# A change to a kernel

A Trainium2 kernel in raw Bass. Each change is traced through the code before it is run; then its result is given, and at the end why.

## The inputs

The reference program's inputs, by name, type and shape:

~~~text
x: float32 [64, 64, 256]
ctx_2048: float32 [64, 64, 256]
L0_attn_w_qkv: float32 [3072, 256]
L0_attn_w_o: float32 [256, 2048]
L0_attn_qn_g: float32 [128]
L0_attn_qn_b: float32 [128]
L0_attn_kn_g: float32 [128]
L0_attn_kn_b: float32 [128]
L0_ffn_W_base: float32 [256, 256]
L0_ffn_b_base: float32 [256]
L0_ffn_router_W: float32 [8, 256]
L0_ffn_A: float32 [8, 16, 256]
L0_ffn_Bw: float32 [8, 256, 16]
L1_attn_Wqkv_w: float32 [288, 256]
L1_attn_Wqkv_b: float32 [288]
L1_attn_out_w: float32 [256, 256]
L1_attn_out_b: float32 [256]
L1_xattn_q_w: float32 [256, 2048]
L1_xattn_q_b: float32 [2048]
L1_xattn_k_w: float32 [256, 2048]
L1_xattn_k_b: float32 [2048]
L1_xattn_v_w: float32 [256, 2048]
L1_xattn_v_b: float32 [2048]
L1_xattn_ki_w: float32 [256, 2048]
L1_xattn_ki_b: float32 [2048]
L1_xattn_vi_w: float32 [256, 2048]
L1_xattn_vi_b: float32 [2048]
L1_xattn_o_w: float32 [2048, 256]
L1_xattn_o_b: float32 [256]
L1_xattn_nq_s: float32 [2048]
L1_xattn_nkt_s: float32 [2048]
L1_xattn_nki_s: float32 [2048]
L1_ffn_w_gate_up: float32 [1408, 256]
L1_ffn_w_down: float32 [256, 704]
~~~

## The kernel

This version passes the check below. Parts that the changes do not touch are left out, as marked.

~~~python
from contextlib import ExitStack
import numpy as np
import concourse.bass as bass
from concourse import mybir
from concourse.alu_op_type import AluOpType as ALU
F32 = mybir.dt.float32
F16 = mybir.dt.float16
BF16 = mybir.dt.bfloat16
ACT = mybir.ActivationFunctionType
AX = mybir.AxisListType.X
P = 128
TILES = 32
SEQ = 64
DM = 256
KC = DM // P
# ... lines 16 to 27 left out
def wait_used(eng, sem, t, buffers, per_tile=1, last=0):
    if isinstance(t, int) and t < buffers:
        return
    eng.wait_ge(sem, (t - buffers) * per_tile + (last or per_tile))
# ... lines 32 to 153 left out
        sb = lambda n, s, t: ctx.enter_context(nc.sbuf_tensor(n + tag, s, t))
# ... lines 155 to 215 left out
class Attend:
    def __init__(self, m, ctx, sem, tag, ps, w_out, v_cols):
        nc, self.m, self.ps, self.w_out, self.v_cols = m.nc, m, ps, w_out, v_cols
        sb = lambda n, s, t=F32: ctx.enter_context(nc.sbuf_tensor(tag + n, s, t))
# ... lines 220 to 233 left out
        self.e_ready = sem("e_ready")
# ... lines 235 to 239 left out
        self.pv_ready, self.pv_count = sem("pv_ready"), 2
# ... lines 241 to 256 left out
    def exponential(self, act, t, scales=(1.0,)):
# ... lines 258 to 262 left out
        last.then_inc(self.e_ready, 1)
    def denominator(self, dve, ch, t):
        dve.wait_ge(self.e_ready, t + 1)
# ... lines 266 to 279 left out
    def copy_transposed(self, act, t):
        act.wait_ge(self.ptr_ready, t + 1)
        wait_used(act, self.pv_ready, t, 1, self.pv_count)
        act.copy(self.pt[:, :, :], self.ptp).then_inc(self.pt_ready, 1)
    def values(self, pe, t, p, r):
        if r == 0:
            pe.wait_ge(self.pt_ready, t + 1)
            pe.wait_ge(self.v_ready, self.v_count * (t + 1))
            wait_used(pe, self.ol_ready, t, 1, 2)
        else:
            pe.wait_ge(self.ol_ready, 2 * t + 1)
        halves = [(b, slice(b * SEQ, (b + 1) * SEQ)) for b in range(2)]
        if self.v_cols < HEADS * HD:
            for j in range(2):
                g = 2 * r + j
                for b, rows in halves:
                    last = pe.matmul(self.ob[:, b, 4 * j:4 * j + 4, :], self.v[rows, p, g * HD:(g + 1) * HD],
                                     self.pt[rows, 2 * g:2 * g + 2, :].rearrange("p k (h s) -> p (k h) s", s=SEQ),
                                     start=True, stop=True)
        else:
            for j in range(8):
                h = 8 * r + j
                for b, rows in halves:
                    last = pe.matmul(self.ob[:, b, j, :], self.v[rows, p, h * HD:(h + 1) * HD],
                                     self.pt[rows, h // 2, (h % 2) * SEQ:(h % 2 + 1) * SEQ], start=True, stop=True)
        last.then_inc(self.pv_ready, 1)
    def high(self, act, t, r):
        act.wait_ge(self.pv_ready, 2 * t + 1 + r)
# ... lines 308 to 332 left out
def attention_gqa(m):
    nc, d = m.nc, m.d
    with ExitStack() as ctx:
        sb = lambda n, s, t=F32: ctx.enter_context(nc.sbuf_tensor("a0_" + n, s, t))
# ... lines 337 to 442 left out
        def _(act):
# ... lines 444 to 451 left out
            def value(t, p):
                act.wait_ge(vp_ready, t + 1)
                wait_used(act, at_.pv_ready, t, 2, 2)
# ... lines 455 to 502 left out
        def _(dve):
# ... lines 504 to 551 left out
            def step(t, p, has_next):
# ... lines 553 to 564 left out
                wait_used(dve, at_.e_ready, t, 1)
# ... lines 566 to 600 left out
        def _(pe):
# ... lines 602 to 676 left out
            def step(t, p, has_next):
# ... lines 678 to 692 left out
                if before:
                    pe.wait_ge(vq_ready, t + 1)
                    at_.values(pe, t - 1, 1 - p, 0)
# ... lines 696 to 698 left out
                if before:
                    at_.project(pe, t - 1, 0)
                    at_.values(pe, t - 1, 1 - p, 1)
# ... lines 702 to 709 left out
            for r in range(2):
                at_.values(pe, t, p, r)
                at_.project(pe, t, r, True)
EXPERTS, RANK, LORA_SCALE = 8, 16, 2.0
def ffn_lora(m):
    nc, d = m.nc, m.d
    H1 = EXPERTS * RANK
    with ExitStack() as ctx:
        sb = lambda n, s, t=F32: ctx.enter_context(nc.sbuf_tensor("f0_" + n, s, t))
# ... lines 719 to 731 left out
        first = sb("first", [P, 1])
# ... lines 733 to 781 left out
        def _(dve):
            ch = Chain(dve, chain, 2, 5, 1)
            def route(t, p):
# ... lines 785 to 788 left out
                ch.link(dve.reduce_max(first[:, :], cand[:, :], AX))
                ch.link(dve.tensor_scalar(pick[:, :], cand[:, :], first[:, :], LORA_SCALE / WS, ALU.is_equal, ALU.mult))
# ... lines 791 to 809 left out
                ln.low(dve, 0, 0)
                dve.wait_ge(const_in, 32)
            def step(t, p, has_next):
                ch.tile(t)
                if started(t):
                    low(t - 1, p - 1)
                if has_next:
                    ln.low(dve, t + 1, (p + 1) % 2)
                if further(t):
                    ln.stats(dve, ch, t + 2, p % 2)
                route(t, p)
                if further(t):
                    ln.normalise(dve, t + 2, p % 2)
                if started(t):
                    add(t - 1, (p - 1) % 4)
            over_tiles(dve, head, step, 4)
            low(TILES - 1, 3)
            add(TILES - 1, 3)
        @block.tensor
        def _(pe):
            def projections(t, p):
                pe.wait_ge(ln.xl_ready, t + 1)
                wait_used(pe, h_ready, t, 2)
                for c in range(KC):
                    last = mm3(pe, a_ps(p), ln.operand(p % 2, c), (wa[0][:, c], wa[1][:, c]), c == 0, c == KC - 1)
                last.then_inc(a_ready, 1)
                wait_used(pe, x_done, t, 4)
                for c in range(KC):
                    last = mm3(pe, y_ps(p), ln.operand(p % 2, c), (wb[0][:, c], wb[1][:, c]), c == 0, False)
                last.then_inc(base_ready, 1)
            def transpose_h(t, p):
                pe.wait_ge(h_ready, t + 1)
                wait_used(pe, hl_ready, t, 1)
                pe.transpose(ht_ps, hm[:, p % 2], m.ident[:, :]).then_inc(ht_ready, 1)
            def expert(t, p):
                pe.wait_ge(hl_ready, t + 1)
                mm3(pe, y_ps(p), (hh[:, p % 2], hl[:, p % 2]), (wB[0][:, :], wB[1][:, :]), False, True).then_inc(y_ready, 1)
            def head():
                ln.transpose(pe, 0, 0)
                ln.transpose(pe, 1, 1)
                projections(0, 0)
            def step(t, p, has_next):
                if started(t):
                    expert(t - 1, (p - 1) % 4)
                if has_next:
                    projections(t + 1, (p + 1) % 4)
                transpose_h(t, p)
                if further(t):
                    ln.transpose(pe, t + 2, p % 2)
            over_tiles(pe, head, step, 4)
            expert(TILES - 1, 3)
XH = 8
XT = SEQ // XH
XU = 2 * XH
XG = 4
VC = XT + 1
ES = 8
XL = XU + 4
def attention_features(m):
    nc, d = m.nc, m.d
    with ExitStack() as ctx:
        sb = lambda n, s, t=F32: ctx.enter_context(nc.sbuf_tensor("x0_" + n, s, t))
        sem = ctx.enter_context(Semaphores(nc, "x0_"))
        ps = ctx.enter_context(nc.psum_tensor("x0_ps", [P, 8, 512], F32))
        ln = LayerNorm(m, ctx, sem, "x0", ps[:, 0, :])
        q_rows = nc.dram_tensor("x0_q_rows", (2, P, 4, DM), F16).ap()
        k_rows = nc.dram_tensor("x0_k_rows", (2, P, 4, DM), F16).ap()
        one_row = sb("one_row", [P, 1])
        fourth = sb("fourth", [P, 2, DM], F16)
        nident = sb("nident", [P, P], F16)
        xhl = sb("xhl", [P, 2, 2, DM], F16)
        chl = sb("chl", [P, 2, 2, DM], F16)
        cf = sb("cf", [P, 2, DM])
        vt = sb("vt", [P, 2, KC, XU, VC])
        q = sb("q", [P, 4, XG, DM], F16)
        k = sb("k", [P, 4, XG, DM], F16)
        mx = sb("mx", [P, 2, 2 * XU], F16)
        shift = sb("shift", [XU, 2, P], F16)
        e = sb("e", [P, ES, KC, DM])
        o = sb("o", [P, 2, XG, DM])
# ... lines 890 to 895 stand in the diff
        c_in, v_in, q_out, k_out, q_in, k_in, shift_in = (
            [sem(f"{n}{i}") for i in range(2)] for n in ("c_in", "v_in", "q_out", "k_out", "q_in", "k_in", "shift_in"))
        chain, xhi_ready, xs_ready, chi_ready, clo_ready = sem("chain"), sem("xhi_ready"), sem("xs_ready"), sem("chi_ready"), sem("clo_ready")
        s1_ready, mx_ready, nm_ready, shift_ready = sem("s1_ready"), sem("mx_ready"), sem("nm_ready"), sem("shift_ready")
        s2_ready, e_ready, pv_ready, o_ready, fin_ready, x_done = (
            sem(n) for n in ("s2_ready", "e_ready", "pv_ready", "o_ready", "fin_ready", "x_done"))
        den_in, rec_ready, rec_in, inv_ready, res_ready = (
            sem(n) for n in ("den_in", "rec_ready", "rec_in", "inv_ready", "res_ready"))
        s1_ps = lambda u: ps[:, u % 4, :].rearrange("p (c n) -> p c n", n=DM)
        s2_ps = lambda u: ps[:, 4 + u % 2, :]
        o_ps = ps[:, 6, :].rearrange("p (g n) -> p g n", n=DM)
        fin_ps = ps[:, 7, :].rearrange("p (i n) -> p i n", n=DM)
        nm_ps = ps[0:XU, 7, 0:P]
        within = lambda t, ahead: not (isinstance(t, int) and t + ahead >= TILES)
        started = lambda t: not (isinstance(t, int) and t < 1)
        block = ctx.enter_context(nc.Block())
        @block.sync
        def _(sp):
            sp.dma_start(one_row[:, :], d["x0_one"]).then_inc(const_in, 16)
            sp.dma_start(gather[:, :, :], d["x0_gather"]).then_inc(const_in, 16)
            def load_context(t, p):
                wait_used(sp, clo_ready, t, 2)
                sp.dma_start(cf[:, p % 2], dram_tile(d["ctx"], t)).then_inc(c_in[p % 2], 16)
            def load_values(t, p):
                wait_used(sp, pv_ready, t, 2, XG)
                sp.dma_start(vt[:, p % 2].rearrange("p c u v -> p (c u v)"), dram_tile(d["ctx_v"], t)).then_inc(v_in[p % 2], 16)
            def rows_out(t, p):
                s = p % 2
                sp.wait_ge(xs_ready, t + 1)
                sp.dma_start(q_rows[s, :, 0:2, :], xhl[:, s]).then_inc(q_out[s], 16)
                sp.dma_start(q_rows[s, :, 2, :], xhl[:, s, 0]).then_inc(q_out[s], 16)
                sp.wait_ge(clo_ready, t + 1)
                sp.dma_start(k_rows[s, :, 1:3, :], chl[:, s]).then_inc(k_out[s], 16)
                sp.dma_start(k_rows[s, :, 0, :], chl[:, s, 0]).then_inc(k_out[s], 16)
            def rows_in(t, p):
                s, b = p % 2, p % 4
                wait_used(sp, s2_ready, t, 4, XU)
                sp.wait_ge(q_out[s], (t - s) * 16 + 32)
                sp.dma_start(q[:, b], q_rows[s].rearrange("(g r) a n -> (r a) g n", g=XG)).then_inc(q_in[s], 16)
                sp.wait_ge(k_out[s], (t - s) * 16 + 32)
                sp.dma_start(k[:, b], k_rows[s].rearrange("(g r) a n -> (r a) g n", g=XG)).then_inc(k_in[s], 16)
            def shift_rows(t, p, r):
                sp.wait_ge(shift_ready, 2 * t + r + 1)
                sp.dma_start(q[3:P:32, p % 4, 2 * r:2 * r + 2, :], shift[:, r]).then_inc(shift_in[r], 16)
# ... lines 940 to 948 stand in the diff
                load_values(0, 0)
                sp.wait_ge(fourth_set, 2)
                for s in range(2):
                    sp.dma_start(q_rows[s, :, 3, :], fourth[:, 0]).then_inc(fourth_out, 16)
                    sp.dma_start(k_rows[s, :, 3, :], fourth[:, 1]).then_inc(fourth_out, 16)
                sp.wait_ge(fourth_out, 64)
                rows_out(0, 0)
                rows_out(1, 1)
                rows_in(0, 0)
                rows_in(1, 1)
                load_context(2, 2)
                shift_rows(0, 0, 0)
            def step(t, p, has_next):
                shift_rows(t, p, 1)
                if within(t, 2):
                    rows_out(t + 2, p + 2)
                if within(t, 3):
                    load_context(t + 3, p + 3)
                if has_next:
                    load_values(t + 1, p + 1)
                if started(t):
                    sums_out(t - 1, p - 1)
# ... lines 971 to 982 stand in the diff
            def split_context(t, p):
                s = p % 2
                pool.wait_ge(c_in[s], (t - s) * 8 + 16)
                if not (isinstance(t, int) and t < 2):
                    pool.wait_ge(k_in[s], (t - s) * 8)
                pool.tensor_tensor(chl[:, s, 0], cf[:, s], m.ones2[:, :], ALU.mult).then_inc(chi_ready, 1)
                pool.wait_ge(chi_ready, t + 1)
                pool.tensor_tensor(chl[:, s, 1], cf[:, s], chl[:, s, 0], ALU.subtract).then_inc(clo_ready, 1)
            def split_x(t, p):
                s = p % 2
                pool.wait_ge(ln.xn_ready, t + 1)
                if not (isinstance(t, int) and t < 2):
                    pool.wait_ge(q_in[s], (t - s) * 8)
                pool.tensor_tensor(xhl[:, s, 0], ln.xn[:, s], m.ones2[:, :], ALU.mult).then_inc(xhi_ready, 1)
                pool.wait_ge(xhi_ready, t + 1)
                pool.tensor_tensor(xhl[:, s, 1], ln.xn[:, s], xhl[:, s, 0], ALU.subtract).then_inc(xs_ready, 1)
            def add(t):
                pool.wait_ge(res_ready, t + 1)
                x = m.x_all[:, at(t), :]
                pool.tensor_tensor(x, x, res[:, :], ALU.add).then_inc(x_done, 1)
            def head():
                ln.pool(pool)
                split_x(0, 0)
                split_context(0, 0)
                ln.pool_step(pool, 1, 1)
                split_x(1, 1)
                split_context(1, 1)
                ln.pool_step(pool, 2, 0)
                split_x(2, 2)
                split_context(2, 2)
            def step(t, p, has_next):
                if within(t, 3):
                    ln.pool_step(pool, t + 3, (p + 3) % 2)
                    split_x(t + 3, p + 3)
                    split_context(t + 3, p + 3)
                if started(t):
                    add(t - 1)
            over_tiles(pool, head, step, 4)
            add(TILES - 1)
        @block.scalar
        def _(act):
            def shifts(t, r):
                act.wait_ge(nm_ready, 2 * t + r + 1)
                wait_used(act, shift_in[r], t, 1, 16)
# ... lines 1027 to 1036 stand in the diff
                shifts(0, 0)
            def step(t, p, has_next):
                first = isinstance(t, int) and t == 0
                for u in range(XU):
                    act.wait_ge(s2_ready, XU * t + u + 1)
                    if u % XG == 0 and not (first and u < ES):
                        act.wait_ge(pv_ready, XG * t + (u - ES) // XG + 1)
                    act.activation(e[:, u % ES].rearrange("p c n -> p (c n)"), s2_ps(u), ACT.Exp,
# ... lines 1045 to 1057 stand in the diff
            inverse_out(TILES - 1)
        @block.vector
        def _(dve):
            ch = Chain(dve, chain, 3, 1)
            def normalise(t, s):
                if not (isinstance(t, int) and t < 2):
                    dve.wait_ge(xs_ready, t - 1)
                ln.normalise(dve, t, s)
            def maximum(t, p, u):
                dve.wait_ge(s1_ready, XU * t + u + 1)
                if u == 0:
                    wait_used(dve, nm_ready, t, 2, 2)
                g, jj = divmod(u, 4)
# ... lines 1071 to 1076 stand in the diff
                dve.wait_ge(inv_ready, t + 1)
                wait_used(dve, x_done, t, 1)
# ... lines 1079 to 1084 stand in the diff
                dve.tensor_scalar(nident[:, :], m.ident[:, :], -1.0, None, ALU.mult).then_inc(zeroed, 1)
                for t in range(3):
                    ln.stats(dve, ch, t, t % 2)
                    normalise(t, t % 2)
                for u in range(XL):
                    maximum(u // XU, u // XU, u % XU)
            def step(t, p, has_next):
                ch.tile(t)
                for u in range(XU):
                    over, v = divmod(u + 4, XU)
                    if within(t, 1 + over):
                        maximum(t + 1 + over, p + 1 + over, v)
                    if u == 5 and started(t):
                        reciprocals(t - 1)
                    if u == 7 and within(t, 3):
# ... lines 1100 to 1106 stand in the diff
            divide(TILES - 1)
        @block.tensor
        def _(pe):
            def rows(u):
                g, jj = divmod(u, 4)
                return g, slice(32 * jj, 32 * jj + 32)
            def wait_scores(t, p, u):
                if u == 0:
                    pe.wait_ge(q_in[p % 2], (t - p % 2) * 8 + 16)
                    pe.wait_ge(k_in[p % 2], (t - p % 2) * 8 + 16)
                if not (isinstance(t, int) and XU * t + u < 4):
                    pe.wait_ge(mx_ready, XU * t + u - 3)
            def wait_shifted(t, p, u):
                if u % 8 == 0:
                    pe.wait_ge(shift_in[u // 8], 16 * t + 16)
                if not (isinstance(t, int) and XU * t + u < 2):
                    pe.wait_ge(e_ready, XU * t + u - 1)
            def scores(p, u, c):
                g, r = rows(u)
                return pe.matmul(s1_ps(u)[:, c], q[r, p % 4, g, c * P:(c + 1) * P], k[r, p % 4, g], start=True, stop=True)
            def shifted_scores(p, u, c):
                g, r = rows(u)
                return pe.matmul(s2_ps(u)[:, c * DM:(c + 1) * DM], k[r, p % 4, g, c * P:(c + 1) * P], q[r, p % 4, g],
                                 start=True, stop=True)
            def both_scores(t1, p1, u1, t2, p2, u2):
                wait_scores(t1, p1, u1)
                wait_shifted(t2, p2, u2)
                scores(p1, u1, 0)
                shifted_scores(p2, u2, 0)
                scores(p1, u1, 1).then_inc(s1_ready, 1)
                shifted_scores(p2, u2, 1).then_inc(s2_ready, 1)
            def only_scores(t, p, u):
                wait_scores(t, p, u)
                scores(p, u, 0)
                scores(p, u, 1).then_inc(s1_ready, 1)
            def only_shifted(t, p, u):
# ... lines 1143 to 1161 stand in the diff
                    pe.wait_ge(shift_ready, 2 * t + 1)
                    wait_used(pe, res_ready, t, 2)
# ... lines 1164 to 1178 stand in the diff
                for u in range(XL - XU):
                    only_scores(1, 1, u)
                for u in range(2):
                    only_shifted(0, 0, u)
            def step(t, p, has_next):
                for u in range(XU):
                    if u == 0:
                        minus_maxima(t, p, 1)
                    if u == 8 and has_next:
                        minus_maxima(t + 1, p + 1, 0)
                    ahead, v = divmod(u + 4, XU)
                    after, w = divmod(u + 2, XU)
                    if within(t, 1 + ahead) and within(t, after):
# ... lines 1192 to 1206 stand in the diff
    with ExitStack() as ctx:
        n_all = sum(src.shape[1] for src, _ in jobs)
        stage = ctx.enter_context(nc.sbuf_tensor(f"bstage{tag}", [1, n_all], F32))
        sem = ctx.enter_context(Semaphores(nc, tag))
        loaded, zeroed, high_done = sem("b_loaded"), sem("b_zeroed"), sem("b_high")
        starts = [sum(src.shape[1] for src, _ in jobs[:i]) for i in range(len(jobs))]
        block = ctx.enter_context(nc.Block())
        @block.sync
        def _(sp):
            for (src, rows), s in zip(jobs, starts):
                sp.dma_start(stage[0:1, s:s + src.shape[1]], src).then_inc(loaded, 16)
            sp.wait_ge(loaded, 16 * len(jobs))
        @block.scalar
        def _(act):
            act.wait_ge(loaded, 16 * len(jobs))
            act.wait_ge(zeroed, len(jobs))
            for (src, rows), s in zip(jobs, starts):
                act.activation(rows[0:1, :], stage[0:1, s:s + src.shape[1]], ACT.Copy, scale=WS).then_inc(high_done, 1)
        @block.vector
        def _(dve):
            for _, rows in jobs:
                dve.memset(rows, 0.0).then_inc(zeroed, 1)
            for i, ((src, rows), s) in enumerate(zip(jobs, starts)):
                dve.wait_ge(high_done, i + 1)
                dve.scalar_tensor_tensor(rows[32:33, :], stage[0:1, s:s + src.shape[1]], WS, rows[0:1, :],
                                         ALU.mult, ALU.subtract)
def attention_cross(m, x1_w):
    nc, d = m.nc, m.d
    NI = HEADS * HD
    with ExitStack() as ctx:
        sb = lambda n, s, t=F32: ctx.enter_context(nc.sbuf_tensor("x1_" + n, s, t))
        sem = ctx.enter_context(Semaphores(nc, "x1_"))
        ps = ctx.enter_context(nc.psum_tensor("x1_ps", [P, 8, 512], F32))
        parts = [x1_w[:, i].rearrange("p t n -> p (t n)") for i in range(2)]
        wq, wk, wv = [[a[:, j * KC * NI:(j + 1) * KC * NI].rearrange("p (c n) -> p c n", c=KC) for a in parts]
                      for j in range(3)]
        wo = [a[:, 3 * KC * NI:] for a in parts]
        bq, bk = (sb(n, [P, NI], F16) for n in ("bq", "bk"))
        bias_rows(m, [(d["x1_bq"], bq[:, :]), (d["x1_bk"], bk[:, :])], "x1")
        ln = LayerNorm(m, ctx, sem, "x1", ps[:, 0, :])
        at_ = Attend(m, ctx, sem, "x1", ps, wo, NI)
        cf = sb("cf", [P, 2, KC, P])
        chi = sb("chi", [P, 2, KC, P], F16)
        clo = sb("clo", [P, 2, KC, P], F16)
        qs = sb("qs", [P, 2, HEADS])
        qk_scale = sb("qk_scale", [P, HEADS])
        bv = sb("bv", [P, HEADS])
        bo = sb("bo", [P, DM])
        q = sb("q", [P, HEADS, P])
        k = sb("k", [P, HEADS, P])
        sq = sb("sq", [P, 4, 512])
        sum4 = sb("sum4", [P, 512])
        sum2 = sb("sum2", [P, 2, P])
        sums = sb("sums", [P, 2, P])
        var = sb("var", [P, 3])
        rms = sb("rms", [P, 3])
        rkd = sb("rkd", [P, P])
        rkb = sb("rkb", [P, P])
        bvh_ready, bvl_ready, bvo_ready, bo_set = (sem(n) for n in ("bvh_ready", "bvl_ready", "bvo_ready", "bo_set"))
        const_in, scale_set, ctx_in = sem("const_in"), sem("scale_set"), [sem(f"ctx_in{i}") for i in range(2)]
        chain = sem("chain")
        chi_ready, clo_ready, proj_ready = sem("chi_ready"), sem("clo_ready"), sem("proj_ready")
        act_left, dve_left = sem("act_left"), sem("dve_left")
        sum4_ready, sum2_ready, sums_ready = sem("sum4_ready"), sem("sum2_ready"), sem("sums_ready")
        ss_ready, var_ready, rms_ready, rkd_ready = sem("ss_ready"), sem("var_ready"), sem("rms_ready"), sem("rkd_ready")
        rkp_ready, rkb_ready = sem("rkp_ready"), sem("rkb_ready")
        at_.v_ready, at_.v_count = act_left, 12
        bv_high, bv_low = (a[:, :, :, :].rearrange("p r h s -> p (r h) s") for a in (at_.oh, at_.ol))
        bank = lambda e: (e + 1) % 4
        further = lambda t: not (isinstance(t, int) and t + 2 >= TILES)
        block = ctx.enter_context(nc.Block())
        @block.sync
        def _(sp):
            sp.dma_start(qs[:, :, :], d["x1_scales"]).then_inc(const_in, 16)
            sp.dma_start(bo[:, :], d["x1_bo"].to_broadcast([P, DM])).then_inc(const_in, 16)
            sp.dma_start(bv[:, :], d["x1_bv"]).then_inc(const_in, 16)
            def load_context(t, p):
                wait_used(sp, clo_ready, t, 2)
                sp.dma_start(cf[:, p].rearrange("p c s -> p (c s)"), dram_tile(d["ctx_t"], t)).then_inc(ctx_in[p], 16)
            load_context(0, 0)
# ... lines 1287 to 1295 left out
        def _(pool):
# ... lines 1297 to 1315 left out
            def factors(t):
                pool.wait_ge(var_ready, t + 1)
                wait_used(pool, at_.e_ready, t, 1)
# ... lines 1319 to 1346 left out
        def _(act):
# ... lines 1348 to 1355 left out
            def value(t, p, g):
                act.wait_ge(proj_ready, 12 * t + 8 + g + 1)
                wait_used(act, at_.pv_ready, t, 2, 2)
# ... lines 1359 to 1397 left out
        def _(dve):
# ... lines 1399 to 1431 left out
            def step(t, p, has_next):
# ... lines 1433 to 1438 left out
                wait_used(dve, at_.e_ready, t, 1)
# ... lines 1440 to 1474 left out
        def _(pe):
# ... lines 1476 to 1518 left out
            def scores(t):
# ... lines 1520 to 1522 left out
                for h in range(HEADS):
                    for b in range(2):
                        tok = slice(b * SEQ, (b + 1) * SEQ)
                        rows = slice(h % 2 * SEQ, (h % 2 + 1) * SEQ)
                        last = pe.matmul(at_.sc[rows, h // 2 * 2 + b, :], q[:, h, tok], k[:, h, tok], start=True, stop=True)
# ... lines 1528 to 1537 left out
            def step(t, p, has_next):
# ... lines 1539 to 1552 left out
                if before:
                    at_.values(pe, t - 1, 1 - p, 0)
                if has_next:
                    front(t + 1, 1 - p, range(2, 4))
                if before:
                    at_.project(pe, t - 1, 0)
                    at_.values(pe, t - 1, 1 - p, 1)
# ... lines 1560 to 1570 left out
            for r in range(2):
                at_.values(pe, t, p, r)
# ... lines 1573 to 1575 left out
def attention_mqa(m, x1_w):
    nc, d = m.nc, m.d
    with ExitStack() as ctx:
        sb = lambda n, s, t=F32: ctx.enter_context(nc.sbuf_tensor("a1_" + n, s, t))
# ... lines 1580 to 1611 left out
        sc_ready, mx_ready, s_ready, e_ready, den_ready, rden_ready = (
            sem(n) for n in ("sc_ready", "mx_ready", "s_ready", "e_ready", "den_ready", "rden_ready"))
        ptr_ready, pt_ready, pv_ready, o_ready, ot_ready, oh_ready, ol_ready = (
            sem(n) for n in ("ptr_ready", "pt_ready", "pv_ready", "o_ready", "ot_ready", "oh_ready", "ol_ready"))
# ... lines 1616 to 1621 left out
        o_ps = ps[:, 6:8, 0:P]
# ... lines 1623 to 1661 left out
        def _(act):
# ... lines 1663 to 1669 left out
            def copy_transposed(t):
                act.wait_ge(ptr_ready, t + 1)
                wait_used(act, pv_ready, t, 1)
                act.copy(pt[:, :, :], ptp).then_inc(pt_ready, 1)
            def exponential(t):
# ... lines 1675 to 1677 left out
                act.activation(e[:, :, :], s[:, :, :], ACT.Exp, scale=AD ** -0.5).then_inc(e_ready, 1)
# ... lines 1679 to 1702 left out
        def _(dve):
            ch = Chain(dve, chain, 2, 1, 1)
            def values(t, p):
                dve.wait_ge(qk_ready, t + 1)
                wait_used(dve, pv_ready, t, 2)
                dve.scalar_tensor_tensor(v[:, p, :], proj[:, 3 * P:3 * P + AD], 1.0 / WS, v_bias[:, :],
                                         ALU.mult, ALU.add).then_inc(v_ready, 1)
            def maximum(t):
# ... lines 1711 to 1713 left out
                wait_used(dve, e_ready, t, 1)
                dve.tensor_tensor(s[:, :, :], sc, spread(mx[:, :], SEQ), ALU.subtract).then_inc(s_ready, 1)
            def denominator(t):
                dve.wait_ge(e_ready, t + 1)
                wait_used(dve, o_ready, t, 1)
# ... lines 1719 to 1721 left out
            def divide(t):
                dve.wait_ge(pv_ready, t + 1)
                dve.wait_ge(rden_ready, t + 1)
                wait_used(dve, ot_ready, t, 1)
                dve.tensor_tensor(o_sb[:, :, :].rearrange("p b (k d) -> p b k d", d=AD),
                                  o_ps.rearrange("p b (k d) -> p b k d", d=AD),
                                  rden[:, :].rearrange("p (k b o) -> p b k o", b=2, o=1).to_broadcast([P, 2, AG, AD]),
                                  ALU.mult).then_inc(o_ready, 1)
# ... lines 1730 to 1744 left out
            def head():
# ... lines 1746 to 1752 left out
                values(0, 0)
            def step(t, p, has_next):
# ... lines 1755 to 1766 left out
                if has_next:
                    values(t + 1, 1 - p)
# ... lines 1769 to 1780 left out
        def _(pe):
# ... lines 1782 to 1793 left out
            def scores(t, p):
# ... lines 1795 to 1797 left out
                for a in range(2):
                    for c in range(2):
                        rows = slice(c * SEQ, (c + 1) * SEQ)
                        for b in range(2):
                            tok = slice(b * SEQ, (b + 1) * SEQ)
                            out = sc[rows, a * 8 + b:a * 8 + 8:2, :]
                            pe.matmul(out, m.identb[:, rows], repeat(maskb[:, :], 4), start=True, stop=False)
                            last = pe.matmul(out, qk[:, p, c, tok], kd[:, 4 * a:4 * a + 4, tok], start=False, stop=True)
                last.then_inc(sc_ready, 1)
            def transpose(t):
                pe.wait_ge(e_ready, t + 1)
# ... lines 1809 to 1812 left out
            def products(t, p):
                pe.wait_ge(pt_ready, t + 1)
                pe.wait_ge(v_ready, t + 1)
                wait_used(pe, o_ready, t, 1)
                for b in range(2):
                    rows = slice(b * SEQ, (b + 1) * SEQ)
                    for k in range(AG):
                        last = pe.matmul(o_ps[:, b, k * AD:(k + 1) * AD], pt[rows, k, :], v[rows, p, :], start=True, stop=True)
                last.then_inc(pv_ready, 1)
            def transpose_o(t):
                pe.wait_ge(o_ready, t + 1)
# ... lines 1824 to 1859 left out
def ffn_quantised(m):
# ... lines 1861 to 1863 left out
    with ExitStack() as ctx:
        sb = lambda n, s, t=F32: ctx.enter_context(nc.sbuf_tensor("f1_" + n, s, t))
# ... lines 1866 to 1891 left out
        chain, zeroed, gup = sem("chain"), sem("zeroed"), sem("gup_ready")
# ... lines 1893 to 1904 left out
        minus_set, minus_ready, shift_ready = sem("minus_set"), sem("minus_ready"), sem("shift_ready")
# ... lines 1906 to 1908 left out
        def _(sp):
            def store(pair, p):
                rows = m.d["out"][pair * 2 * P:(pair + 1) * 2 * P, :] if isinstance(pair, int) else \
# ... lines 1912 to 1914 left out
                sp.dma_start(rows.rearrange("(t p) d -> p t d", p=P), m.x_all[:, tiles, :]).then_inc(x_out[p], 16)
# ... lines 1916 to 1923 left out
        def _(pool):
            def mean_shift(t, p):
                wait_used(pool, shift_ready, t, 1)
# ... lines 1927 to 1930 left out
                pool.tensor_tensor(shift[:, p], minus_mean[:, :], ln.rstd[:, p], ALU.mult).then_inc(shift_ready, 1)
# ... lines 1932 to 1946 left out
        def _(act):
# ... lines 1948 to 1955 left out
            def normalise(t, p):
                act.wait_ge(shift_ready, t + 1)
# ... lines 1958 to 1992 left out
        def _(dve):
# ... lines 1994 to 2014 left out
            def head():
                dve.memset(rnd[:, 0], ROUND).then_inc(rnd_set, 1)
                dve.memset(rnd[:, 1], -ROUND).then_inc(rnd_set, 1)
                dve.memset(hq[:, :, :].rearrange("p a n -> p (a n)"), 0.0).then_inc(zeroed, 1)
                dve.wait_ge(zeroed, 1)
# ... lines 2020 to 2083 left out
def quantise_weights(m, ctx, ps, w1, w2, s1, s2):
    nc, d = m.nc, m.d
    G1, C2 = 2 * FF // P, -(-FF // P)
    sb = lambda n, s, t=F32: ctx.enter_context(nc.sbuf_tensor("fw_" + n, s, t))
# ... lines 2088 to 2100 left out
    rows = [s1[:, j * P:(j + 1) * P] for j in range(G1)] + [s2[:, j * P:(j + 1) * P] for j in range(KC)]
# ... lines 2102 to 2131 left out
    def _(act):
        for i, dst in enumerate(rows):
# ... lines 2134 to 2158 left out
def host_layout(i):
# ... lines 2160 to 2194 left out
    v = c.transpose(0, 2, 1).reshape(-1, KC, P, XU, XT).transpose(0, 2, 1, 3, 4)
    out["ctx_v"] = f(np.concatenate([v, np.ones_like(v[..., :1])], -1).reshape(-1, P, KC * XU * VC))
    one = np.zeros((P, 1), np.float32)
    one[::XT] = 1.0
    gather = np.zeros((4, 32, 2, 4, XT), np.float32)
    for jj in range(4):
        gather[jj, np.arange(XT), 0, jj, np.arange(XT)] = 1.0
        gather[jj, XT, 1, jj] = 1.0
    out["x0_gather"] = gather.reshape(P, 2, 32)
# ... lines 2204 to 2214 left out
    rows = lambda w: f(w.reshape(-1, P, w.shape[1]).transpose(1, 0, 2).reshape(P, -1))
    out["f1_gu"] = rows(a["L1_ffn_w_gate_up"])
    out["f1_down"] = rows(a["L1_ffn_w_down"])
# ... lines 2218 to 2230 left out
~~~

## The check

Each version is built for the chip and then run in the instruction-level simulator with its race detector on. The run must end, and the outputs must be finite and agree with the reference within bounds. A version can fail by a data race, a semaphore race, a deadlock, NaN or inf, wrong values, a read of memory that it has not written, or a refusal by the build. The simulator fills memory that was never written with NaN and refuses most reads of bytes that still belong to an earlier tile.

## Change 1, to the kernel above

~~~diff
--- before.py
+++ after.py
@@ -890,6 +890,7 @@
         gather = sb("gather", [P, 2, 32])
         den = sb("den", [P, 32])
         rec = sb("rec", [P, 32])
+        rec_rows = sb("rec_rows", [P, XG, DM])
         inverse = sb("inverse", [P, DM])
         res = sb("res", [P, DM])
         const_in, zeroed, fourth_set, fourth_out = sem("const_in"), sem("zeroed"), sem("fourth_set"), sem("fourth_out")
@@ -940,9 +941,10 @@
             def sums_out(t, p):
                 sp.wait_ge(o_ready, 2 * t + 2)
                 sp.dma_start(den[:, :], o[XT:P:32, p % 2]).then_inc(den_in, 16)
-            def sums_back(t, p):
+            def sums_back(t):
                 sp.wait_ge(rec_ready, t + 1)
-                sp.dma_start(o[XT:P:32, p % 2], rec[:, :]).then_inc(rec_in, 16)
+                wait_used(sp, fin_ready, t, 1, 2)
+                sp.dma_start(rec_rows[XT:P:32], rec[:, :]).then_inc(rec_in, 16)
             def head():
                 load_context(0, 0)
                 load_context(1, 1)
@@ -971,12 +973,12 @@
                 if within(t, 2):
                     rows_in(t + 2, p + 2)
                 if started(t):
-                    sums_back(t - 1, p - 1)
+                    sums_back(t - 1)
                 if has_next:
                     shift_rows(t + 1, p + 1, 0)
             over_tiles(sp, head, step, 4)
             sums_out(TILES - 1, 3)
-            sums_back(TILES - 1, 3)
+            sums_back(TILES - 1)
             sp.wait_ge(rec_in, 16 * TILES)
         @block.gpsimd
         def _(pool):
@@ -1027,10 +1029,10 @@
                 act.copy(shift[:, r], nm_ps).then_inc(shift_ready, 1)
             def values_out(t, p, r):
                 act.wait_ge(pv_ready, XG * t + 2 * (r + 1))
-                wait_used(act, fin_ready, t, 2)
+                wait_used(act, fin_ready, t, 2, 2)
                 act.copy(o[:, p % 2, 2 * r:2 * r + 2], o_ps).then_inc(o_ready, 1)
             def inverse_out(t):
-                act.wait_ge(fin_ready, t + 1)
+                act.wait_ge(fin_ready, 2 * t + 2)
                 wait_used(act, res_ready, t, 1)
                 act.copy(inverse[:, :], fin_ps[:, 1]).then_inc(inv_ready, 1)
             def head():
@@ -1045,13 +1047,13 @@
                                    scale=XT ** -0.5).then_inc(e_ready, 1)
                     if u == 0:
                         shifts(t, 1)
-                    if u == 2 and not first:
+                    if u == 3 and not first:
                         values_out(t - 1, p - 1, 1)
                     if u == 9 and has_next:
                         shifts(t + 1, 0)
-                    if u == 10:
+                    if u == 11:
                         values_out(t, p, 0)
-                    if u == 13 and not first:
+                    if u == 14 and not first:
                         inverse_out(t - 1)
             over_tiles(act, head, step, 4)
             values_out(TILES - 1, 3, 1)
@@ -1071,6 +1073,7 @@
                 c = XU * (g // 2) + 4 * jj + 2 * (g % 2)
                 dve.reduce_max(mx[:, p % 2, c:c + 2], s1_ps(u), AX).then_inc(mx_ready, 1)
             def reciprocals(t):
+                dve.wait_ge(zeroed, 3)
                 dve.wait_ge(den_in, 16 * t + 16)
                 dve.reciprocal(rec[:, :], den[:, :]).then_inc(rec_ready, 1)
             def divide(t):
@@ -1079,6 +1082,7 @@
                 dve.tensor_tensor(res[:, :], fin_ps[:, 0], inverse[:, :], ALU.mult).then_inc(res_ready, 1)
             def head():
                 dve.memset(ps[:, 6, :], 0.0).then_inc(zeroed, 1)
+                dve.memset(rec_rows[:, :, :], 0.0).then_inc(zeroed, 1)
                 dve.memset(fourth[:, 0], 0.0).then_inc(fourth_set, 1)
                 dve.wait_ge(const_in, 32)
                 dve.tensor_scalar(fourth[:, 1], m.ones2[:, :], one_row[:, :], None, ALU.mult).then_inc(fourth_set, 1)
@@ -1100,7 +1104,7 @@
                         ln.stats(dve, ch, t + 3, (p + 3) % 2)
                     if u == 9 and within(t, 3):
                         normalise(t + 3, (p + 3) % 2)
-                    if u == 12 and started(t):
+                    if u == 13 and started(t):
                         divide(t - 1)
             over_tiles(dve, head, step, 4)
             reciprocals(TILES - 1)
@@ -1143,19 +1147,20 @@
                 wait_shifted(t, p, u)
                 shifted_scores(p, u, 0)
                 shifted_scores(p, u, 1).then_inc(s2_ready, 1)
-            def values(t, p, g):
-                pe.wait_ge(e_ready, XU * t + 4 * g + 4)
-                if g == 0:
-                    pe.wait_ge(v_in[p % 2], (t - p % 2) * 8 + 16)
-                    wait_used(pe, o_ready, t, 1, 2)
-                if g == 2:
-                    pe.wait_ge(o_ready, 2 * t + 1)
-                for n in range(KC):
-                    for jj in range(4):
-                        u = 4 * g + jj
-                        last = pe.matmul(o_ps[32 * jj:32 * jj + VC, g % 2, :], vt[:, p % 2, n, u, :], e[:, u % ES, n, :],
-                                         start=n == 0, stop=n == KC - 1)
-                last.then_inc(pv_ready, 1)
+            def values(t, p, g, n):
+                if n == 0:
+                    pe.wait_ge(e_ready, XU * t + 4 * g + 4)
+                    if g == 0:
+                        pe.wait_ge(v_in[p % 2], (t - p % 2) * 8 + 16)
+                        wait_used(pe, o_ready, t, 1, 2)
+                    if g == 2:
+                        pe.wait_ge(o_ready, 2 * t + 1)
+                for jj in range(4):
+                    u = 4 * g + jj
+                    last = pe.matmul(o_ps[32 * jj:32 * jj + VC, g % 2, :], vt[:, p % 2, n, u, :], e[:, u % ES, n, :],
+                                     start=n == 0, stop=n == KC - 1)
+                if n == KC - 1:
+                    last.then_inc(pv_ready, 1)
             def minus_maxima(t, p, r):
                 pe.wait_ge(mx_ready, XU * t + 8 * r + 8)
                 if r:
@@ -1164,15 +1169,18 @@
                 else:
                     wait_used(pe, shift_ready, t, 1, 2)
                 pe.matmul(nm_ps, mx[:, p % 2, XU * r:XU * r + XU], nident[:, :], start=True, stop=True).then_inc(nm_ready, 1)
-            def gather_output(t, p, shifts):
-                pe.wait_ge(rec_in, 16 * t + 16)
-                pe.wait_ge(shift_ready, shifts)
-                for i in range(2):
-                    for g in range(XG):
-                        last = pe.matmul(fin_ps[32 * g:32 * g + 32, i, :], gather[:, i, :], o[:, p % 2, g, :], start=True, stop=True)
+            def gather_output(t, p, i, shifts):
+                if i == 0:
+                    pe.wait_ge(o_ready, 2 * t + 2)
+                    pe.wait_ge(shift_ready, shifts)
+                else:
+                    pe.wait_ge(rec_in, 16 * t + 16)
+                for g in range(XG):
+                    rows = rec_rows[:, g, :] if i else o[:, p % 2, g, :]
+                    last = pe.matmul(fin_ps[32 * g:32 * g + 32, i, :], gather[:, i, :], rows, start=True, stop=True)
                 last.then_inc(fin_ready, 1)
             def head():
-                pe.wait_ge(zeroed, 2)
+                pe.wait_ge(zeroed, 3)
                 for u in range(XU):
                     only_scores(0, 0, u)
                 minus_maxima(0, 0, 0)
@@ -1192,15 +1200,17 @@
                         both_scores(t + 1 + ahead, p + 1 + ahead, v, t + after, p + after, w)
                     elif within(t, after):
                         only_shifted(t + after, p + after, w)
-                    if u == 0 and started(t):
-                        values(t - 1, p - 1, 3)
-                    if u in (4, 8, 12):
-                        values(t, p, u // 4 - 1)
-                    if u == 12 and started(t):
-                        gather_output(t - 1, p - 1, 2 * t + 3 if has_next else 2 * t + 2)
+                    if u in (0, 2) and started(t):
+                        values(t - 1, p - 1, 3, u // 2)
+                    if u % 2 == 0 and u >= 4:
+                        values(t, p, u // 4 - 1, u % 4 // 2)
+                    if u in (11, 13) and started(t):
+                        gather_output(t - 1, p - 1, u // 13, 2 * t + 3 if has_next else 2 * t + 2)
             over_tiles(pe, head, step, 4)
-            values(TILES - 1, 3, 3)
-            gather_output(TILES - 1, 3, 2 * TILES)
+            for n in range(KC):
+                values(TILES - 1, 3, 3, n)
+            for i in range(2):
+                gather_output(TILES - 1, 3, i, 2 * TILES)
 RMS_EPS = 1e-6
 def bias_rows(m, jobs, tag):
     nc = m.nc
~~~

### Trace

1. The diff, in order.
- New SBUF `rec_rows` [128, 4, 256] F32, 4096 bytes per partition.
- `sums_back` writes `rec_rows[XT:P:32]` instead of `o`, and waits on `fin_ready`. Two callers follow.
- ACT: `values_out` and `inverse_out` use two `fin_ready` counts per tile. Their places move to u 3, 11 and 14.
- DVE: `reciprocals` waits `zeroed` 3, a memset of `rec_rows` is added, and `divide` moves to u 13.
- PE: `values` splits by `n`. `gather_output` splits by `i`: i=0 waits `o_ready`, i=1 waits `rec_in`. The head waits `zeroed` 3. The schedule and the tail follow. Banks 6 and 7 are touched.

2. Shapes, legality and space. XT = 8, so `rec_rows[8:128:32]` is partitions 8, 40, 72, 104 with 4*256 elements, 4096 in all. `rec` is 128*32 = 4096. The DMA steps partitions in dim 0 only. The matmul operands are F32 SBUF like `o`, and the output is 256 columns in bank 7. The growth is 4 KiB and the total cannot be formed, since allocations are omitted.

3. Is every byte of `rec_rows` written before the first read? The memset covers [128, 4, 256]. `zeroed` counts bank 6, `rec_rows`, then `nident`: 3. PE waits 3 in its head. The DMA write of tile 0 waits `rec_ready` 1, whose reciprocal follows `dve.wait_ge(zeroed, 3)`. The memset is therefore ordered before both.

4. Are the values right? `gather[:, 1]` is 1.0 only on row 8 of each block, so it picks the reciprocals, and all other rows are finite zeros. `gather[:, 0]` uses rows 0..7. Row 8 of `o` now holds a denominator sum with weight 0. The arithmetic is unchanged.

5. Does splitting `values` disturb the accumulation? For g=0, n=0 starts at u=4 and n=1 adds at u=6; g=1 runs at 8 and 10, g=2 at 12 and 14, g=3 at 0 and 2 of the next step. No other bank 6 matmul stands between n=0 and n=1 of one group. The Trainium skill's PSUM page says a start clears the bits of the whole bank in the written quadrants, but the other half's group has already finished when this happens. The sums hold.

6. Slot reuse of `o`. `values_out(t)` for t=2 waits `fin_ready` 2, for t=31 it waits 60: both gathers of t-2. The i=1 gather waited `rec_in`, which follows `rec_ready`, which follows `den_in`, so the DMA read of `o` has also landed.

7. `rec`, `den` and `rec_rows` reuse. `sums_back(5)` waits `fin_ready` (5-1)*2+2 = 10, both gathers of tile 4. `reciprocals(5)` overwrites `rec` after `den_in` 96. That DMA follows `o_ready` 12, then ACT's `values_out(5, r=1)`, then PE `values(5, 3, 1)` in step 6 at u=2, then gather i=1 of tile 4 in step 5 at u=13, then `rec_in` of tile 4. `den` is overwritten only after `sums_back(4)` has waited `rec_ready`. Each `rec_in` increment is likewise complete before the next DMA is issued, so no threshold is met by a mixture.

8. Deadlock, middle trip t=5. PE issues `values(4,3,1)` at u=2, and ACT copies after exponential 3. PE at u=4 needs `o_ready` 10 and `e_ready` 84, both available. ACT at u=8 needs `pv_ready` 21, given at PE u=6. ACT's copy at u=11 needs 22, from PE u=10. PE at u=11 needs `o_ready` 10 and `shift_ready` 13, the latter from ACT's u=9. PE at u=12 needs `o_ready` 11, from ACT's u=11. PE at u=13 needs `rec_in` 80, from DVE's u=5 and SP. ACT's exponential 14 needs `s2_ready` from PE u=12, then `inverse_out(4)` needs `fin_ready` 10 from u=13. DVE `divide(4)` at u=13 waits for that, while of DVE PE at u=14 and u=15 needs only the maxima from u=10 and u=11. No cycle appears. The first step skips the t-1 parts.

9. Bank 7 in the steady state. Gather i=0 of tile t-1 writes `fin_ps[:, 0]` in step t at u=11. Is `divide(t-2)` finished reading it? At u=0 of the same step `minus_maxima(t, p, 1)` runs `wait_used(pe, res_ready, t, 2)`, which is `res_ready` >= t-1. For t=31 it is 30, so `divide(29)` is done before gather of tile 30. ACT's read of `nm_ps` is closed by `shift_ready` 2t+3, or 64 in the last step. Between i=0 and i=1 nobody reads, since `inverse_out` waits for both counts.

10. Bank 7 in the tail. After the loop PE runs `values(31, 3, n)` and then `gather_output(31, 3, 0, 64)`. The question is whether `divide(30)`, in DVE's step 31 at u=13, has read `fin_ps[:, 0]`. There is no step 32, hence no `minus_maxima` with `res_ready` >= 31. The waits of the i=0 gather are `o_ready` 64 and `shift_ready` 64.

11. Following `o_ready` 64: it comes from ACT `values_out(31, 3, 1)`, which waits `pv_ready` 128 and `fin_ready` 60. Before it on ACT stands `inverse_out(30)`, which waits `fin_ready` 62 and `res_ready` 30, that is `divide(29)`. So ACT's own read of bank 7 is ordered, but `divide(30)` is not: it only starts after that copy's `inv_ready` 31. `e_ready` 512 for `values(31, 3)` comes from ACT exponentials, which wait on `s2_ready` and `pv_ready` only. `mx_ready` gives nothing, because `within(31, 1)` is false and DVE issues no maximum in step 31. No path leads from `divide(30)` to this PE write.

12. In the old code the gather of tile 31 waited `rec_in` 512 first. That follows `rec_ready` 32 from `reciprocals(31)`, which DVE issues after `divide(30)`; the i=1 gather still has this path. Moving the wait to i=1 removed it from the i=0 write, whose columns `divide(30)` reads. DVE reads all 128 partitions and PE writes all four quadrants of bank 7. The PSUM page warns that two engines on one bank and quadrant need a semaphore between them. The body of `over_tiles` is not printed; nothing shown suggests that it joins the engines after the last step.

13. Weighing. Steady-state ordering, counts, initial contents and arithmetic close. What remains is the unordered pair in the tail: PE's i=0 gather of tile 31 writing `fin_ps[:, 0]` against DVE's `divide(30)` reading it. A detector that follows ordering should report it whatever the timing. Wrong values would be only a consequence on some schedules. The forecast is a data race on PSUM bank 7.

Verdict before the run: it fails with a data race (chance of passing: 10 in 100).

### Result

The version failed with a data race.

~~~text
PsumBankConflict: PSUM bank conflict (core 0): PE WRITE(x0_ps) and the earlier DVE READ(x0_ps) both use PSUM bank 7, partitions 0-31, and nothing orders them: the earlier instruction is DVE instruction #1665 and engine PE is only synchronized with DVE instructions through #1664.
Prior Instruction I-5490 : DVE TensorTensor wait:S[x0_x_done]>=30 out=[dt.float32@x0_res_set:[[256, 128], [1, 256]]] in=[dt.float32@x0_ps_set+3584:[[4096, 128], [1, 256]], dt.float32@x0_inverse_set:[[256, 128], [1, 256]]] op=AluOpType.mult  update:S[x0_res_ready]++1
Current Instruction I-7622 :  PE Matmult wait:S[x0_shift_ready]>=64 out=[dt.float32@x0_ps_set+3584:[[4096, 32], [1, 256]]] in=[dt.float32@x0_o_set+1024:[[2048, 128], [1, 256]], dt.float32@x0_gather_set:[[64, 128], [1, 32]]] start_tensor_calc=True stop_tensor_calc=True tile_size=(128, 32) tile_position=(0, 0) 
~~~

## Trying a fix

Steps 10 to 12 found it: I-5490 is `divide(30)`, named by `x0_x_done` >= 30, and I-7622 is `gather_output(31, 3, 0, 64)`, named by `x0_shift_ready` >= 64 together with the operand `x0_o_set+1024`, slot 1 of `o`. The i=0 branch must itself wait for the previous tile's `res_ready`.

~~~diff
--- before.py
+++ after.py
@@ -1174,4 +1174,5 @@
                     pe.wait_ge(o_ready, 2 * t + 2)
                     pe.wait_ge(shift_ready, shifts)
+                    wait_used(pe, res_ready, t, 1)
                 else:
                     pe.wait_ge(rec_in, 16 * t + 16)
~~~

For tile 31 the new wait is `res_ready` >= 31, given by `divide(30)`, which itself follows `inverse_out(30)`. Both bank 7 readers are then closed. `divide(30)` needs only `inv_ready` 31 and `x_done` 30, both fed by work before the PE tail, so no cycle arises. Earlier tiles already meet the count through `minus_maxima`. No space is added. A second fault in a left-out line remains a small risk. Chance of passing: 90 in 100.

The patched version passed the check.

The passing run confirms that the added wait cures the fault in the simulator; the patched version was not run on a chip. In the loop its count is already met through `minus_maxima`, so it adds order only in the tail. All it gives up there is the unsafe overlap of the i = 0 gather with `divide(30)`. A `res_ready` wait for `TILES - 1` before the tail's gathers would serve as well.

## Why change 1 failed

Accesses by two engines to one PSUM bank and quadrant must be ordered; the Trainium skill's PSUM page states this rule. Before the change the single `rec_in` wait, though named for a DMA, also kept the gather behind DVE's previous divide. The page says that the chip does not arbitrate: a collision raises an error and colliding reads mostly return wrong data. A chip is exposed too; whether the two overlap in time there is not run.

The trace in hindsight. The forecast of a data race on bank 7 was right. Steps 10 and 11 decided it: they name the pair that the message reports, and their counts hold. Step 12 gives the lost path correctly.

Step 12 rested in part on the body of `over_tiles`, which is left out; the message settles that it does not order this pair. Step 2 could not total the space; the run got past the build, so that doubt is settled. The patched version's pass bears out steps 3 to 8 within the simulator.

To carry over. When an operation is split and its old semaphore wait goes to the later half, list every access, read or write, that the wait also ordered and check the earlier half's accesses against each, above all in the tail after the loop, where the next step's waits are missing.
